# A change to a kernel

A Trainium2 kernel in raw Bass. Each change is traced through the code before it is run; then its result is given, and at the end why.

## The inputs

From the reference program:

~~~python
kernel_name = 'mk_macaron_d4_jaxref_r8_1ab274'
~~~

The reference program's inputs, by name, type and shape:

~~~text
L0_attn_x: float32 [1, 2048, 128]
L0_attn_w_qkv: float32 [128, 384]
L0_attn_w_out: float32 [128, 128]
L0_attn_pos_bias: float32 [44, 16]
L0_attn_scale_embed: float32 [44, 8]
L0_attn_if_gain: float32 [16]
L0_ffn_w_gate: float32 [352, 128]
L0_ffn_w_up: float32 [352, 128]
L0_ffn_w_down: float32 [128, 352]
L1_attn_wq: float32 [128, 128]
L1_attn_bq: float32 [128]
L1_attn_wk: float32 [128, 128]
L1_attn_bk: float32 [128]
L1_attn_wv: float32 [128, 128]
L1_attn_bv: float32 [128]
L1_attn_wo: float32 [128, 128]
L1_attn_bo: float32 [128]
L1_ffn_wqkv: float32 [2, 128, 1536]
L1_ffn_q_scale: float32 [2, 64]
L1_ffn_k_scale: float32 [2, 64]
L1_ffn_wo: float32 [2, 512, 128]
L1_ffn_ln_g: float32 [2, 128]
L1_ffn_ln_b: float32 [2, 128]
L1_ffn_w1: float32 [2, 128, 682]
L1_ffn_b1: float32 [2, 682]
L1_ffn_w2: float32 [2, 341, 128]
L1_ffn_b2: float32 [2, 128]
L2_attn_Wq: float32 [128, 128]
L2_attn_bq: float32 [128]
L2_attn_Wk: float32 [128, 128]
L2_attn_bk: float32 [128]
L2_attn_Wv: float32 [128, 128]
L2_attn_bv: float32 [128]
L2_attn_Wo: float32 [128, 128]
L2_attn_bo: float32 [128]
L2_ffn_w_router: float32 [8, 128]
L2_ffn_w1: float32 [128, 2048]
L2_ffn_w2: float32 [2048, 128]
L3_attn_Wq: float32 [128, 128]
L3_attn_bq: float32 [128]
L3_attn_Wk: float32 [128, 128]
L3_attn_bk: float32 [128]
L3_attn_Wv: float32 [128, 128]
L3_attn_bv: float32 [128]
L3_attn_Wp: float32 [128, 128]
L3_attn_bp: float32 [128]
L3_attn_rel_bias_table: float32 [32, 16]
L3_ffn_Wr: float32 [128, 8]
L3_ffn_br: float32 [8]
L3_ffn_W1: float32 [8, 128, 512]
L3_ffn_b1: float32 [8, 512]
L3_ffn_W2: float32 [8, 512, 128]
L3_ffn_b2: float32 [8, 128]
~~~

## The kernel

This version passes the check below. Parts that the changes do not touch are left out, as marked.

~~~python
from contextlib import ExitStack
import numpy as np
import concourse.bass as bass
from concourse import mybir
ALU = mybir.AluOpType
ACT = mybir.ActivationFunctionType
AXX = mybir.AxisListType.X
F32 = mybir.dt.float32
BF16 = mybir.dt.bfloat16
I32 = mybir.dt.int32
N = 2048
NT = 16
# ... lines 13 to 17 left out
SPLIT = 2.0 ** 22 + 1.0
ONES = float(np.frombuffer(np.array([0x3F803F80], np.uint32).tobytes(), np.float32)[0])
def const_arrays():
    f = np.float32
    c = {}
    ident = np.eye(128, dtype=f)
    shift = np.zeros((128, 128), f)
    shift[np.arange(127), np.arange(1, 128)] = 1
    carry = np.zeros((128, 128), f)
    carry[127, 0] = 1
    blk = (np.arange(128)[:, None] // 8 == np.arange(16)[None, :]).astype(f)
    blk8 = (np.arange(128)[:, None] // 8 == np.arange(128)[None, :] // 8).astype(f)
    c["c_mats"] = np.concatenate([ident, ident[::-1], shift, carry, blk, blk8], axis=1)
    sel = np.zeros((2, 3, 16, 2, 128), f)
    for k in range(2):
        for h in range(16):
            sel[k, :, h, k, 8 * h:8 * h + 8] = 1
    c["c_sel"] = sel.reshape(96, 256)
    t = np.arange(128)[:, None, None] + 128 * np.arange(2)[None, :, None]
    c["c_lmask"] = np.where(t < np.array(OFFS)[None, None, :], f(NEG), f(0)).astype(f).reshape(128, 2 * NJ)
    p = np.arange(128)[:, None]
    k = np.arange(192)[None, :] - 64
    d = p - k
    band = np.where((d >= 0) & (d <= 64), f(0), f(NEG)).astype(f)
    first = np.where(k < 0, f(NEG), band).astype(f)
    c["c_band"] = np.concatenate([band, first], axis=1)
    half = np.arange(0, 64, 2, dtype=f)
    inv = (f(1) / np.power(f(10000), half / f(64))).astype(f)
    fr = np.arange(N, dtype=f)[:, None] * inv[None, :]
    base = (half + f(0.4 * 64)) / f(1.4 * 64)
    power = (np.arange(N, dtype=f) - f(N // 2)) / f(32)
    sc = np.power(base[None, :], power[:, None]).astype(f)
    co, si = np.cos(fr), np.sin(fr)
    rt = np.stack([np.concatenate([co * sc, co * sc], 1), np.concatenate([-si * sc, si * sc], 1),
                   np.concatenate([co / sc, co / sc], 1), np.concatenate([-si / sc, si / sc], 1)], 1)
    c["c_rot"] = np.ascontiguousarray(rt.astype(f).reshape(NT, 128, 256).transpose(1, 0, 2)).reshape(128, NT * 256)
    idx = (f(np.pi / 2) * np.arange(1, N + 1, dtype=f) / f(N)).astype(f)
    scs = np.stack([np.sin(idx), np.cos(idx)], 1).astype(f)
    c["c_sc"] = np.ascontiguousarray(scs.reshape(NT, 128, 2).transpose(1, 0, 2)).reshape(128, 32)
    lt = (np.arange(8)[None, :] < np.arange(8)[:, None]).astype(f).reshape(1, 64)
    eye = np.eye(8, dtype=f).reshape(1, 64)
    c["c_lt"] = np.repeat(np.concatenate([lt, eye], 1), 128, 0)
# ... lines 60 to 65 stand in the diff
    hot = np.zeros((32, 2, 384), f)
    neg = np.zeros((16, 2, 384), f)
    for y in range(383):
        for v, dl in ((0, 255 - y), (1, y - 127)):
            if dl >= 0:
                hot[bucket[dl], v, y] += 1
                hot[31, v, y] -= 1
            else:
                neg[:, v, y] = NEG
    c["c_hot"] = hot.reshape(32, 768)
    c["c_neg"] = neg.reshape(16, 768)
    return c
class Queue:
    def __init__(self, sem):
        self.sem, self.count, self.items, self.waited = sem, 0, [], {}
    def wait(self, *tokens):
        for t in tokens:
            if not t:
                continue
            if isinstance(t, list):
                self.wait(*t)
            elif self.waited.get(t[0].num, 0) < t[1]:
                self.waited[t[0].num] = t[1]
                self.items.append(lambda e, t=t: e.wait_ge(t[0], t[1]))
    def do(self, fn, *tokens):
        self.wait(*tokens)
        self.count += 1
        self.items.append(lambda e: fn(e).then_inc(self.sem, 1))
        return (self.sem, self.count)
    def now(self):
        return (self.sem, self.count) if self.count else None
    def tt(self, o, a, b, op, *w):
        return self.do(lambda e: e.tensor_tensor(o, a, b, op), *w)
    def ts(self, o, a, s1, s2, op0, op1, *w):
# ... lines 100 to 102 left out
    def stt(self, o, a, s, b, op0, op1, *w):
        return self.do(lambda e: e.scalar_tensor_tensor(o, a, s, b, op0, op1), *w)
    def red(self, o, a, op, *w, neg=None, mag=None):
        return self.do(lambda e: e.tensor_reduce(o, a, AXX, op, negate=neg, apply_absolute_value=mag), *w)
    def copy(self, o, a, *w):
        return self.do(lambda e: e.tensor_copy(o, a), *w)
    def act(self, o, a, f, *w, bias=0.0, scale=1.0, acc=None):
        return self.do(lambda e: e.activation(o, a, f, bias=bias, scale=scale, accum_out=acc), *w)
    def fill(self, o, v, *w):
        return self.do(lambda e: e.memset(o, v), *w)
    def recip(self, o, a, *w):
        return self.do(lambda e: e.reciprocal(o, a), *w)
    def mm(self, parts, *w):
        def fn(e):
            for o, l, r, a, z in parts:
                last = e.matmul(o, l, r, start=a, stop=z, skip_group_check=True)
            return last
        return self.do(fn, *w)
    def tr(self, parts, ident, *w):
        def fn(e):
            for o, a in parts:
                k = a.shape[0]
                last = e.transpose(o, a, ident[0:k, 0:k])
            return last
        return self.do(fn, *w)
class DmaSem:
    def __init__(self, sem):
        self.sem, self.count = sem, 0
    def load(self, q, o, a, *w):
        q.wait(*w)
        self.count += 16
        q.items.append(lambda e: e.dma_start(o, a).then_inc(self.sem, 16))
        return (self.sem, self.count)
class Arena:
    def __init__(self, t, size):
        self.t, self.size, self.at = t, size, 0
    def f32(self, *shape, parts=128):
        n = int(np.prod(shape))
        a = self.t[0:parts, self.at:self.at + n]
        self.at += n + (n & 1)
        assert self.at <= self.size, ("arena", self.at, self.size)
        return shaped(a, shape)
    def bf16(self, *shape, parts=128):
        n = int(np.prod(shape))
        m = (n + 1) // 2
        a = self.t[0:parts, self.at:self.at + m].bitcast(BF16)
        self.at += m + (m & 1)
        assert self.at <= self.size, ("arena", self.at, self.size)
        return shaped(a[:, 0:n], shape)
def shaped(a, shape):
# ... lines 153 to 155 left out
    return a.rearrange("p (%s) -> p %s" % (" ".join(names), " ".join(names)),
                       **{x: s for x, s in zip(names[1:], shape[1:])})
def bc(a, shape, *at):
    for x in at:
        a = a.unsqueeze(x)
    return a.broadcast_to(list(shape))
class Prog:
    pass
def build(nc, I, out, scr):
    ctx = ExitStack()
    with ctx:
        def sb(name, n):
            return ctx.enter_context(nc.sbuf_tensor(name, [128, n], F32))
        def sem(name):
            return ctx.enter_context(nc.semaphore(name))
        g = Prog()
        g.I, g.scr = I, scr
        g.X = shaped(sb("X", 2048)[:, :], (NT, 128))
        g.XN = shaped(sb("XN", 2048)[:, :], (NT, 128))
        g.XT = sb("XT", 2052)
        g.C = sb("C", 128 * 4 + 16 + 128)
        g.identb = ctx.enter_context(nc.sbuf_tensor("identb", [128, 128], BF16))
        g.st = shaped(sb("st", 96)[:, :], (NT, 6))
        g.mv = shaped(sb("mv", 32)[:, :], (NT, 2))
        g.rs = sb("rs", 16)
        g.half = sb("halves", 16)
        g.wr = Arena(sb("WR", 4200), 4200)
        g.ar = Arena(sb("AR", 41500), 41500)
        ps = ctx.enter_context(nc.psum_tensor("ps", [128, 4096], F32))
        g.ps = ps
        g.bank = [ps[:, 512 * b:512 * b + 512] for b in range(8)]
        g.free = [None] * 8
        g.early = {}
        V, A, G, P, S = (Queue(sem(n)) for n in ("s_dve", "s_act", "s_pool", "s_pe", "s_sp"))
        g.V, g.A, g.G, g.P, g.S = V, A, G, P, S
        g.l0_ready = False
        g.d_x, g.d_c, g.d_w, g.d_out, g.d_scr, g.d_w2 = (
            DmaSem(sem(n)) for n in ("d_x", "d_c", "d_w", "d_out", "d_scr", "d_w2"))
        g.d_st = [DmaSem(sem("d_st%d" % i)) for i in range(2)]
        g.d_ms = [DmaSem(sem("d_ms%d" % i)) for i in range(4)]
        g.d_ps = [DmaSem(sem("d_ps%d" % i)) for i in range(4)]
# ... lines 197 to 199 left out
        g.ident, g.anti, g.shift, g.carry = (g.C[:, 128 * i:128 * i + 128] for i in range(4))
# ... lines 201 to 205 left out
        stages = [l0_ffn, l0_attn, l0_ffn, l1_ffn, l1_attn, l1_ffn,
# ... lines 207 to 212 left out
        S.wait(t, *[(d.sem, d.count) for d in [g.d_scr] + g.d_ps])
        block = ctx.enter_context(nc.Block())
        @block.vector
        def _(e):
# ... lines 217 to 219 left out
        def _(e):
# ... lines 221 to 223 left out
        def _(e):
# ... lines 225 to 227 left out
        def _(e):
# ... lines 229 to 231 left out
        def _(e):
# ... lines 233 to 235 left out
def barrier(g):
    tokens = [q.now() for q in (g.V, g.A, g.G, g.P)]
    for q in (g.V, g.A, g.G, g.P, g.S):
        q.wait(*tokens)
    g.free = [None] * 8
def statistics(g, src, c, *w):
    V, G = g.V, g.G
    ts = [V.do(lambda e, k=k: e.bn_stats(g.st[:, 4 * c + k, :], src[k]), *w) for k in range(4)]
    for k in range(4):
        t = V.do(lambda e, k=k: e.bn_aggr(g.mv[:, 4 * c + k, :], g.st[:, 4 * c + k, :]), ts[k])
    cols = slice(4 * c, 4 * c + 4)
# ... lines 247 to 266 left out
def turn(g, src, dst, ready, scale=None, bias=None, shifted=False, banks=(0, 1)):
    A, V, P = g.A, g.V, g.P
    out = []
    for c in range(4):
# ... lines 271 to 273 left out
        cols = slice(512 * c, 512 * c + 512)
# ... lines 275 to 286 left out
def quant(g, dst, src, ng, m, *w):
    V, G = g.V, g.G
# ... lines 289 to 292 left out
    t1 = V.ts(r, s, (1.0 / 6.0) * (1.0 + 2.0 ** -22), 1e-12, ALU.mult, ALU.max, t)
    ts = V.ts(s, s, 1.0 / 6.0, 1e-12, ALU.mult, ALU.max, t)
    t = V.recip(r, r, t1)
    t = V.tt(a, src, bc(r, sh, 2), ALU.mult, t)
    t2 = V.stt(b, a, SPLIT, a, ALU.mult, ALU.subtract, t)
    t3 = g.A.act(c, a, ACT.Abs, t)
    t3 = V.ts(ai, c, 1.0, None, ALU.is_lt, None, t3)
    t2 = V.stt(b, a, SPLIT, b, ALU.mult, ALU.subtract, t2)
# ... lines 301 to 303 left out
def l0_ffn(g):
    V, A, G, P, S = g.V, g.A, g.G, g.P, g.S
    ar = g.ar
    if not g.l0_ready:
        g.l0_ready = True
        g.wr.at = 0
        g.wgu = g.wr.f32(704)
        g.wdt = g.wr.f32(3, 128)
        W = ar.f32(1120)
# ... lines 313 to 335 left out
    tn = normalize(g, g.X, g.XN, g.t_x)
    tx = []
    for c in range(4):
        x4 = g.XN[:, 4 * c:4 * c + 4, :].rearrange("p a (b k) -> p (a b) k", k=16)
        mm = [z[:, 0:32] for z in m[0]]
        t = quant(g, x4, x4, 32, mm, tn[4 * c:4 * c + 4], V.now())
        tx += [t] * 4
    tT = turn(g, g.XN, g.XT, tx)
# ... lines 344 to 362 left out
    def down(c):
# ... lines 364 to 370 left out
        te = [g.free[6], g.free[7]]
        parts = []
# ... lines 373 to 379 left out
    def add(c):
# ... lines 381 to 391 left out
def l0_attn(g):
    V, A, G, P, S = g.V, g.A, g.G, g.P, g.S
    ar = g.ar
    I = g.I
    W = ar.f32(512)
# ... lines 397 to 406 left out
    NPR, LS, LT = 12, 4, 8
# ... lines 408 to 412 left out
    SM = ar.f32(4, NJ, 16)
    mx = ar.f32(4, 16)
    sm = ar.f32(4, 16)
    EP = ar.bf16(4, NJ, 3, 16)
# ... lines 417 to 424 left out
    tw = g.d_w.load(S, sel32, I["c_sel"])
# ... lines 426 to 434 left out
    tn = normalize(g, g.X, g.XN)
    tT = turn(g, g.XN, g.XT, tn)
    tq = []
    for c in range(4):
        for k, dst, o in ((0, QT, 0), (1, KT, PAD), (2, VT, PAD)):
# ... lines 440 to 445 left out
    g.free[2] = g.free[3] = [g.free[2], g.free[3]]
# ... lines 447 to 450 left out
    def score_steps(c):
# ... lines 452 to 459 left out
        def gather(j, first, last):
            gr, b = j // 8, j // 8 % 2
# ... lines 462 to 470 left out
        for gr in range(6):
# ... lines 472 to 480 left out
    def soft_steps(c):
# ... lines 482 to 504 left out
        def split(k):
            t = G.tt(SM[:, k, :, :], SM[:, k, :, :], EP[:, k, :, 0, :], ALU.subtract, tkn[k])
            t1 = A.act(EP[:, k, :, 1, :], SM[:, k, :, :], ACT.Copy, t)
# ... lines 508 to 528 left out
    def value_steps(c):
        pair = {}
        def spread(j):
            b = 5 + j % 2
            t = P.mm([(g.bank[b], sel[:, j % 2, :], ET[:, c % 2, j // 2, :], True, True)], tet[c, j // 2],
                     g.free[b], tsel)
            s = j % NPR
            o = PAD + 512 * c - OFFS[j]
            pair[j] = V.tt(PV[s], g.bank[b], VT[:, o:o + 512], ALU.mult, t, pvf[s], tv, tq[:c + 1])
            g.free[b] = pair[j]
            if j == NJ - 1:
                etf[c % 2] = t
            if j % 2:
                pair[j] = G.tt(PV[s - 1], PV[s - 1], PV[s], ALU.add, pair[j], pair[j - 1])
                pvf[s] = pair[j]
# ... lines 544 to 571 left out
    for _, k, i in order:
        lists[k][0][i]()
def l1_ffn(g):
    V, A, G, P, S = g.V, g.A, g.G, g.P, g.S
    ar = g.ar
    I = g.I
    tn = normalize(g, g.X, g.XN)
    band = ar.bf16(2, 192)
    b32 = ar.f32(2, 192)
    tb = g.d_b.load(S, b32, I["c_band"])
    tband = V.copy(band, b32, tb)
    mark = ar.at
    XF = g.XN
    tx = tn
    for l in range(2):
        ar.at = mark
        g.wr.at = 0
# ... lines 589 to 593 left out
        LG = g.wr.f32(2)
        B2 = g.wr.f32(128)
        QS = g.wr.f32(4, 64)
# ... lines 597 to 604 left out
        tw = g.d_w2.load(S, QS, I["h_qs"][l])
        KTA = ar.f32(4, 64 + 2048)
        rq = ar.f32(NT, 256)
        trot = [g.d_ms[c].load(S, rq[:, 4 * c:4 * c + 4, :],
                               I["c_rot"][:, 1024 * c:1024 * c + 1024].rearrange("p (a b) -> p a b", a=4))
                for c in range(4)]
        QK = ar.f32(3, 1024)
        T2 = ar.f32(1024)
        SQ = ar.f32(1024)
# ... lines 614 to 619 left out
        PB = ar.f32(3, 8, 192)
        PT = ar.f32(8, 128)
        PTP = ar.f32(8, 128, parts=64)
        OT = ar.f32(2, 4, 128)
        H2 = ar.f32(2, 4, 128)
        XC = ar.f32(4, 64)
        GS = ar.f32(2, 512)
        HT = ar.f32(2, 3, 512)
        tz = [V.fill(g.XT[64:128, 0:1], 0.0), G.fill(KTA[:, :, 0:64], 0.0), G.fill(VP[:, 7, :], 0.0)]
        tT = turn(g, XF, g.XT, tx, shifted=True)
# ... lines 630 to 636 left out
        last = {"t2": None, "sq": None, "s": None}
        qkr, tkt, tqt, trn, te, tp, tv, tpt, tot, tnb, tpr, trq, txo = ({} for _ in range(13))
# ... lines 639 to 660 left out
        def rotate(i):
# ... lines 662 to 664 left out
            for j in range(2):
                b, t, sq = tpr[i, j]
                src = g.bank[b].rearrange("p (h d) -> p h d", h=8)
# ... lines 668 to 674 left out
            tr = V.red(rn[:, r, :], SQ.rearrange("p (a b) -> p a b", b=64), ALU.add, tpr[i, 0][2], tpr[i, 1][2],
                       rnfree[r])
            last["sq"] = tr
            t1 = G.tt(QK[:, q2, :], QK[:, q2, :], T2, ALU.add, ta)
# ... lines 679 to 682 left out
            t2 = G.tt(ko, ko, bc(rn[:, r, 8:16], [128, 8, 64], 2), ALU.mult, t, t1)
# ... lines 684 to 734 left out
        def turn_weights(i, k):
# ... lines 736 to 744 left out
            g.free[b] = V.copy(PTP[:, 4 * k:4 * k + 4, :].rearrange("p a b -> p (a b)"),
                               g.bank[b][0:64, :], t, ptfree[0])
            tpt[i].append(g.free[b])
# ... lines 748 to 752 left out
        def values(i):
# ... lines 754 to 756 left out
            for n in range(16):
                h = n // 4 * 2 + n % 2
                o = g.bank[b][64 * (h % 2):64 * (h % 2) + 64, 128 * (h // 2):128 * (h // 2) + 128]
                if n % 4 < 2:
                    parts.append((o, VS[:, i % 7, 64 * h:64 * h + 64], PT[:, h, :], True, False))
                else:
                    parts.append((o, VP[:, vp, 64 * h:64 * h + 64], PTP[:, h, :], False, True))
            t = P.mm(parts, g.free[b], tpt[i], tv[i], tv.get(i - 1), tz)
            ptfree[0] = vfree[i % 7] = vpfree[vp] = t
            g.free[b] = tot[i] = A.act(OT[:, i % 2, :, :].rearrange("p a b -> p (a b)"), g.bank[b], ACT.Copy, t,
                                       otfree[i % 2])
        def outward(i):
            b = bank()
            t = P.mm([(g.bank[b][:, 0:128], OT[:, i % 2, k, :], WO[:, k, :], k == 0, k == 3) for k in range(4)],
                     tot[i], g.free[b])
            otfree[i % 2] = t
            g.free[b] = txo[i] = V.tt(XF[:, i, :], g.bank[b][:, 0:128], XF[:, i, :], ALU.add, t, tT)
        def shift(c):
            own = XF[:, 4 * c:4 * c + 4, :]
            to = [txo[i] for i in range(4 * c, 4 * c + 4)]
            txc[c] = G.copy(XC[:, c, :], XF[:, 4 * c + 3, 64:128], to)
            t1 = G.copy(H2[:, c % 2, :, 0:64], own[:, :, 0:64], to, h2free[c % 2])
            b = bank()
            o = g.bank[b][:, 0:256].rearrange("p (a b) -> p a b", b=64)
            parts = [(o, g.shift, own[:, :, 64:128], True, False),
                     (o[:, 1:4, :], g.carry, own[:, 0:3, 64:128], False, c == 0)]
            if c:
                parts.append((o[:, 0, :], g.carry, XC[:, c - 1, :], False, True))
            tm = P.mm(parts, to, g.free[b], txc.get(c - 1))
            g.free[b] = t = A.act(H2[:, c % 2, :, 64:128], o, ACT.Copy, tm, h2free[c % 2])
            tb2[c] = G.tt(own, own, bc(B2, [128, 4, 128], 1), ALU.add, tm, txc[c], t1, tw)
            four = [H2[:, c % 2, k, :] for k in range(4)]
            th2[c] = center(g, four, four, c, statistics(g, four, c, t, t1))
        def turn_h(c):
            b = bank()
            t = P.tr([(g.bank[b][:, 128 * k:128 * k + 128], H2[:, c % 2, k, :]) for k in range(4)], g.ident, th2[c],
                     g.free[b])
            h2free[c % 2] = t
            g.free[b] = txt[c] = A.act(g.XT[:, 512 * c:512 * c + 512], g.bank[b], ACT.Identity, t, scale=LG[:, 0:1],
                                       bias=LG[:, 1:2])
        def up(c):
            tht[c] = []
            rh = g.XT[:, 512 * c:512 * c + 512]
            for m in range(3):
                r, n = min(128, 341 - 128 * m), (3 * c + m) % 2
                b1, b0 = bank(), bank()
                t1 = P.mm([(g.bank[b1][0:r, :], W1[:, 341 + 128 * m:341 + 128 * m + r], rh, True, True)], txt[c],
                          g.free[b1])
                t0 = P.mm([(g.bank[b0][0:r, :], W1[:, 128 * m:128 * m + r], rh, True, True)], g.free[b0])
                t1 = A.act(GS[0:r, n, :], g.bank[b1][0:r, :], ACT.Gelu, t1, gsfree[n], bias=B1[0:r, 3 + m:4 + m])
                g.free[b1] = t1
                t = V.stt(HT[0:r, c % 2, m, :], g.bank[b0][0:r, :], B1[0:r, m:m + 1], GS[0:r, n, :],
                          ALU.add, ALU.mult, t0, t1, htfree[c % 2])
                g.free[b0] = gsfree[n] = t
                tht[c].append(t)
        def down(c):
# ... lines 813 to 816 left out
            for k in range(4):
                for m in range(3):
                    r = min(128, 341 - 128 * m)
                    parts.append((g.bank[b][:, 128 * k:128 * k + 128], HT[0:r, c % 2, m, 128 * k:128 * k + 128],
                                  W2[0:r, m, :], m == 0, m == 2))
            htfree[c % 2] = t = P.mm(parts, tht[c], g.free[b])
            xs = XF[:, 4 * c:4 * c + 4, :].rearrange("p a b -> p (a b)")
            g.free[b] = t = V.tt(xs, g.bank[b], xs, ALU.add, t, tb2[c])
            if l == 1:
                txn[c] = V.stt(g.X[:, 4 * c:4 * c + 4, :], XF[:, 4 * c:4 * c + 4, :], 0.5,
                               g.X[:, 4 * c:4 * c + 4, :], ALU.mult, ALU.add, t)
                if c == 3:
                    settled(g, 3, txn[3])
        order = ((proj_q, 0), (proj_k, 0), (rotate, 0), (scores, 3), (proj_v, 0), (divide, 4), (turn_k, 2),
                 (turn_q, 2), (exps0, 3), (values, 5), (exps1, 3), (outward, 6), (turn_weights0, 4), (exps2, 3),
                 (turn_weights1, 4))
        scale_rotation(0)
        for i in range(NT + 10):
            if i + 1 < NT:
                scale_rotation(i + 1)
            for step, lag in order:
                if 0 <= i - lag < NT:
                    step(i - lag)
            for step, lag in ((down, 13), (up, 12), (turn_h, 11), (shift, 10)):
                if i >= lag and (i - lag) % 4 == 0 and i - lag < NT:
                    step((i - lag) // 4)
        barrier(g)
        tx = [None] * 16
def attn8(g, pre, names, scale, causal):
    V, A, G, P, S = g.V, g.A, g.G, g.P, g.S
    ar = g.ar
    I = g.I
# ... lines 849 to 866 stand in the diff
    if causal:
# ... lines 868 to 890 stand in the diff
        g.d_b.load(S, hot, I["c_hot"])
        g.d_b.load(S, neg, I["c_neg"])
        t = g.d_b.load(S, tab, I["L3_attn_rel_bias_table"])
        t0 = P.mm([(g.bank[6][0:16, 0:384], tab, hot[:, 0:384], True, True)], t, g.free[6])
        t1 = P.mm([(g.bank[7][0:16, 0:384], tab, hot[:, 384:768], True, True)], g.free[7])
        t0 = V.tt(neg[:, 0:384], neg[:, 0:384], g.bank[6][0:16, 0:384], ALU.add, t0)
        t1 = V.tt(neg[:, 384:768], neg[:, 384:768], g.bank[7][0:16, 0:384], ALU.add, t1)
# ... lines 898 to 904 stand in the diff
                ap = bass.AP(src.tensor, src.offset + h * 768 + v * 384, [[1, 128], [1, 256]])
# ... lines 906 to 946 stand in the diff
            thb = A.act(HBB[:, 3, :, :], HB, ACT.Copy, tl)
            tl = load_bias(1, thb)
        elif n == 1:
            tl = A.act(HBB[:, 0, :, :], HB, ACT.Copy, tl)
            tl = V.tt(HB, HB, HBB[:, 0, :, :], ALU.subtract, tl)
# ... lines 952 to 1148 stand in the diff
        t = P.mm([(g.bank[b][:, 128 * k:128 * k + 128], g.XT[:, 512 * c + 128 * k:512 * c + 128 * k + 128], W[:, 3, :],
                   True, True) for k in range(4)], tT[c], g.free[b])
        xs = g.X[:, 4 * c:4 * c + 4, :].rearrange("p a b -> p (a b)")
        g.free[b] = V.tt(xs, g.bank[b], xs, ALU.add, t, tb)
        settled(g, c, g.free[b])
def l1_attn(g):
    attn8(g, "L1a_", ("wq", "wk", "wv", "wo"), 0.25, False)
def l3_attn(g):
    attn8(g, "L3a_", ("wq", "wk", "wv", "wo", "wqr", "wkr"), 8.0 ** -0.5, True)
def l2_attn(g):
    V, A, G, P, S = g.V, g.A, g.G, g.P, g.S
    ar = g.ar
    I = g.I
    W = ar.f32(4, 128)
    bq = ar.f32(2)
    bb = ar.f32(3, 128)
    sc = ar.f32(NT, 2)
    for k, n in enumerate(("wq", "wk", "wv", "wo")):
        g.d_w.load(S, W[:, k, :], I["L2a_" + n])
    g.d_w.load(S, bq, I["L2a_bq"])
    g.d_w.load(S, bb, I["L2a_bb"])
    tw = g.d_w.load(S, sc, I["c_sc"])
    QT = ar.f32(2048)
    KV = ar.f32(2, 256)
    VO = ar.f32(NT, 130)
    KS = ar.f32(NT, 2, 128)
    R4 = ar.f32(2, 144)
    T1 = ar.f32(2, 144)
    T3 = ar.f32(2, 144)
    tn = normalize(g, g.X, g.XN)
    tT = turn(g, g.XN, g.XT, tn)
    to = G.fill(VO[:, :, 128:130], 1.0)
    tq = []
    for c in range(4):
        b = 2 + c % 2
        t = P.mm([(g.bank[b], W[:, 0, :], g.XT[:, 512 * c:512 * c + 512], True, True)], tT[c], g.free[b], tw)
        g.free[b] = A.act(QT[:, 512 * c:512 * c + 512], g.bank[b], ACT.Relu, t, bias=bq[:, 0:1])
        tq.append(g.free[b])
    kvf = [None, None]
    tk = []
    for i in range(NT):
        b = 4 + i % 2
        t = P.mm([(g.bank[b][:, 0:256], g.XT[:, 128 * i:128 * i + 128],
                   W[:, 1:3, :].rearrange("p a b -> p (a b)"), True, True)], g.free[b], tT[i // 4])
        t1 = V.tt(KV[:, i % 2, 0:128], g.bank[b][:, 0:128], bb[:, 0, :], ALU.add, t, kvf[i % 2])
        t2 = V.tt(VO[:, i, 0:128], g.bank[b][:, 128:256], bb[:, 1, :], ALU.add)
        g.free[b] = t2
        for k in range(2):
            t = V.ts(KS[:, i, k, :], KV[:, i % 2, 0:128], 0.0, sc[:, i, k:k + 1], ALU.max, ALU.mult, t1)
        kvf[i % 2] = t
        tk += [t, t2]
    for k in range(2):
        t = P.mm([(g.bank[6 + k][:, 0:129], KS[:, i, k, :], VO[:, i, 0:129], i == 0, i == NT - 1) for i in range(NT)],
                 g.free[6 + k], tk, to)
        V.tt(R4[:, k, 0:128], g.bank[6 + k][:, 0:128], g.blk8, ALU.mult, t)
        g.free[6 + k] = tr4 = V.ts(R4[:, k, 128:144], g.blk, g.bank[6 + k][:, 128:129], None, ALU.mult, None)
    tf = [None, None]
    tao = []
    for i in range(NT):
        b = 2 + i % 2
        q = i % 2
        t = P.mm([(g.bank[b][:, 0:288], QT[:, 128 * i:128 * i + 128], R4.rearrange("p a b -> p (a b)"), True, True)],
                 g.free[b], tq, tr4)
        t = V.ts(T1[:, q, :], g.bank[b][:, 0:144], sc[:, i, 0:1], None, ALU.mult, None, t, tf[q])
        t = V.stt(T3[:, q, :], g.bank[b][:, 144:288], sc[:, i, 1:2], T1[:, q, :], ALU.mult, ALU.add, t)
        g.free[b] = t
        t = V.ts(T3[:, q, 128:144], T3[:, q, 128:144], 1e-4, None, ALU.max, None, t)
        t = V.recip(T3[:, q, 128:144], T3[:, q, 128:144], t)
        t = V.tt(g.XN[:, i, :].rearrange("p (h d) -> p h d", h=16), T3[:, q, 0:128].rearrange("p (h d) -> p h d", h=16),
                 bc(T3[:, q, 128:144], [128, 16, 8], 2), ALU.mult, t, tT)
        tf[q] = t
        tao.append(t)
    tb = G.tt(g.X, g.X, bc(bb[:, 2, :], [128, NT, 128], 1), ALU.add, tn, tw)
    g.P.wait(tk)
    tT = turn(g, g.XN, g.XT, tao)
    for c in range(4):
        b = 4 + c % 2
        t = P.mm([(g.bank[b][:, 128 * k:128 * k + 128], g.XT[:, 512 * c + 128 * k:512 * c + 128 * k + 128], W[:, 3, :],
                   True, True) for k in range(4)], tT[c], g.free[b])
        xs = g.X[:, 4 * c:4 * c + 4, :].rearrange("p a b -> p (a b)")
        g.free[b] = V.tt(xs, g.bank[b], xs, ALU.add, t, tb)
        settled(g, c, g.free[b])
def moe(g, nf, top2):
    V, A, G, P, S = g.V, g.A, g.G, g.P, g.S
    ar = g.ar
    I = g.I
# ... lines 1235 to 1239 left out
    LT = ar.f32(2, 8, 8)
    g.d_w.load(S, WR, I[pre + "wr"])
    g.d_w.load(S, BR, I[pre + "br"]) if not top2 else None
    tw = g.d_w.load(S, LT, I["c_lt"])
    if not top2:
# ... lines 1245 to 1247 left out
        g.d_w.load(S, B1, I[pre + "b1"])
        tw = g.d_w.load(S, B2, I[pre + "b2"])
# ... lines 1250 to 1256 left out
    BE = ar.f32(NT, 64)
    TM = ar.f32(NT, 64)
    tn = normalize(g, g.X, g.XN)
    tT = turn(g, g.XN, g.XT, tn)
# ... lines 1261 to 1267 left out
    g.free[2] = t
# ... lines 1269 to 1276 left out
    tm = TM.rearrange("p i (e j) -> p i e j", e=8)
    pe, pj = bc(L, s88, 3), bc(L, s88, 2)
    last = t
    for i in range(NT):
        t = V.tt(be[:, i], pj[:, i], pe[:, i], ALU.is_gt, last)
        t2 = V.tt(tm[:, i], pj[:, i], pe[:, i], ALU.is_equal)
    t = V.tt(TM, TM, bc(LT[:, 0, :, :].rearrange("p a b -> p (a b)"), [128, NT, 64], 1), ALU.mult, t2, tw)
    t = V.tt(BE, BE, TM, ALU.add, t)
    tr = V.red(L2.rearrange("p i e -> p (i e)"), BE.rearrange("p i (e j) -> p (i e) j", e=8), ALU.add, t)
# ... lines 1286 to 1291 left out
    else:
        t = V.tt(BE, BE, bc(LT[:, 1, :, :].rearrange("p a b -> p (a b)"), [128, NT, 64], 1), ALU.add, tr)
        for i in range(NT):
            t2 = V.tt(tm[:, i], be[:, i], pj[:, i], ALU.mult, t)
        t2 = V.red(BE[:, :, 0:8], TM.rearrange("p i (e j) -> p i e j", e=8), ALU.add, t2, t)
# ... lines 1297 to 1342 left out
    parts = []
# ... lines 1344 to 1354 left out
    g.free[b] = txs[4 * c + 3]
# ... lines 1356 to 1385 left out
    for pre, src, names, tr in (("L1a_", "L1_attn_", ("wq", "wk", "wv", "wo"), True),
                                ("L3a_", "L3_attn_", ("Wq", "Wk", "Wv", "Wp"), False),
                                ("L2a_", "L2_attn_", ("Wq", "Wk", "Wv", "Wo"), True)):
# ... lines 1389 to 1414 left out
def program(nc, arrays):
    named, I = {}, {}
    for name, v in arrays.items():
        named["in_" + name] = v
        I[name] = nc.dram_tensor("in_" + name, v.shape, mybir.dt.from_np(v.dtype), kind="ExternalInput").ap()
    out = nc.dram_tensor("out_0", (128, NT, 128), F32, kind="ExternalOutput").ap()
    scr = {"parts": nc.dram_tensor("scr_parts", (2, 3, 128, 2048), BF16, kind="Internal").ap(),
           "bias": nc.dram_tensor("scr_bias", (16, 768), F32, kind="Internal").ap()}
# ... lines 1423 to 1432 left out
~~~

## The check

Each version is built for the chip and then run in the instruction-level simulator with its race detector on. The run must end, and the outputs must be finite and agree with the reference within bounds. A version can fail by a data race, a semaphore race, a deadlock, NaN or inf, wrong values, a read of memory that it has not written, or a refusal by the build. The simulator fills memory that was never written with NaN and refuses most reads of bytes that still belong to an earlier tile.

## Change 1, to the kernel above

~~~diff
--- before.py
+++ after.py
@@ -60,6 +60,8 @@
     ang = np.arange(N, dtype=f)[None, :] * (f(1) / np.power(f(10000), np.arange(0, 8, 2, dtype=f) / f(8))).astype(f)[:, None]
     co, si = np.cos(ang).astype(f), np.sin(ang).astype(f)
     c["c_rot8"] = np.tile(np.stack([np.concatenate([co, co]), np.concatenate([-si, si])], 1), (16, 1, 1)).astype(f)
+    copy = np.arange(128) // 8 % 4
+    c["c_rep"] = np.stack([copy == 0, -1.0 * (copy >= 2), -1.0 * (copy % 2 == 1), copy > 0], 1).astype(f)
     n = np.arange(0, 256)
     big = 16 + (np.log(np.maximum(n, 1).astype(f) / f(16)) / f(np.log(8.0)) * f(16)).astype(np.int32)
     bucket = np.where(n < 16, n, np.minimum(big, 31))
@@ -849,18 +851,22 @@
     W = ar.f32(6 if causal else 4, 128)
     bqk = ar.f32(4 if causal else 2)
     bvb = ar.f32(2, 128)
+    MK = ar.f32(4)
     for k in range(len(names)):
         g.d_w.load(S, W[:, k, :], I[pre + names[k]])
     g.d_w.load(S, bqk, I[pre + "bqk"])
+    g.d_w.load(S, MK, I["c_rep"])
     tw = g.d_w.load(S, bvb, I[pre + "bvo"])
-    SK = ar.bf16(2, 2, 4, 2048)
+    slots = 2 if causal else 4
+    RC = ar.f32(2, 2048)
+    REP = ar.f32(4, 128)
+    QK = ar.f32(2, slots, 2048)
+    MQK = ar.bf16(2, slots, 2048)
+    HI = ar.bf16(4, 512)
     VV = ar.f32(NT, 16, 9)
     AO = g.XN
     MX = ar.f32(2, 4, 4, 4)
-    MN = ar.f32(2, 16)
-    MR = ar.f32(2, 16)
-    MP = ar.bf16(2, 3, 16)
-    MT = ar.bf16(2, 512)
+    MN = ar.f32(2, 4, 128)
     OT = ar.f32(2, 512)
     RD = ar.f32(2, 4, 4)
     thb = None
@@ -868,23 +874,20 @@
         HBB = ar.bf16(4, 16, 256)
         antib = ar.bf16(128)
         V.copy(antib, g.anti)
-    mark = ar.at
-    ring = 3 if causal else 4
-    F = ar.f32(ring, 512)
-    R = ar.f32(ring, 512)
-    CP = ar.bf16(ring, 3, 512)
-    if causal:
-        F2 = ar.f32(ring, 512)
+        F2 = ar.f32(2, 512)
         HB = ar.f32(16, 256)
         g.wr.at = 0
         ROT = g.wr.f32(2, 2048)
         trot = g.d_r.load(S, ROT, I["c_rot8"])
+    PB = HB.rearrange("p a b -> p (a b)").rearrange("p (a b) -> p a b", a=4) if causal else ar.f32(4, 1024)
+    tmn = G.fill(MN.rearrange("p a b c -> p (a b c)"), 0.0)
+    trep = None
+    for gr in range(4):
+        one = g.ident[:, 32 * gr:32 * gr + 32].rearrange("p (h d) -> p h d", h=4)
+        trep = G.copy(REP[:, gr, :].rearrange("p (h n d) -> p h n d", h=4, n=4), bc(one, [128, 4, 4, 8], 2))
+    tov = G.fill(VV[:, :, :, 8:9], 1.0) if not causal else None
     tn = normalize(g, g.X, g.XN)
     tT = turn(g, g.XN, g.XT, tn)
-    tones = []
-    for s in range(2):
-        for kind, v in ((1, ONES), (0, 0.0)):
-            tones.append(G.fill(SK[64:67, s, kind, :, :].rearrange("p a b -> p (a b)").bitcast(F32), v, G.now()))
     if causal:
         xn = VV.rearrange("p a b c -> p (a b c)")
         hot, neg, tab = xn[0:32, 0:768], xn[0:16, 768:1536], xn[0:32, 1536:1552]
@@ -898,7 +901,7 @@
         g.free[6], g.free[7] = t0, t1
         t = g.d_scr.load(S, g.scr["bias"], neg, t0, t1)
         S.wait(t)
-        tneg = t
+        tov = G.fill(VV[:, :, :, 8:9], 1.0, t)
         src = g.scr["bias"]
         def load_bias(v, t):
             for h in range(16):
@@ -906,41 +909,7 @@
                 tl = g.d_h.load(S, HB[:, h, :], ap, t)
             return tl
         tl = load_bias(0, None)
-    ff = [None] * ring
-    tscr = []
-    tf = {}
-    def project(m):
-        c, k = divmod(m, 2)
-        b, n = 2 + k, m % ring
-        cols = slice(512 * c, 512 * c + 512)
-        t = P.mm([(g.bank[b], W[:, k, :], g.XT[:, cols], True, True)], g.free[b], tT[c], tw)
-        t = A.act(F[:, n, :], g.bank[b], ACT.Identity, t, ff[n], bias=bqk[:, k:k + 1])
-        g.free[b] = t
-        if causal:
-            t2 = P.mm([(g.bank[b + 2], W[:, 4 + k, :], g.XT[:, cols], True, True)], g.free[b + 2])
-            t2 = A.act(F2[:, n, :], g.bank[b + 2], ACT.Identity, t2, ff[n], bias=bqk[:, 2 + k:3 + k])
-            g.free[b + 2] = t2
-            t = V.tt(F[:, n, :], F[:, n, :], ROT[:, 0, cols], ALU.mult, t, trot)
-            t2 = G.tt(F2[:, n, :], F2[:, n, :], ROT[:, 1, cols], ALU.mult, t2, trot, tones[-1])
-            t = [t, t2]
-        tf[m] = t
-    def part(m):
-        c, k = divmod(m, 2)
-        n = m % ring
-        t = tf[m]
-        if causal:
-            t = V.tt(F[:, n, :], F[:, n, :], F2[:, n, :], ALU.add, t)
-        t1 = A.act(CP[:, n, 0, :], F[:, n, :], ACT.Copy, t)
-        t = V.tt(R[:, n, :], F[:, n, :], CP[:, n, 0, :], ALU.subtract, t1)
-        tf[m] = t
-    def part2(m):
-        c, k = divmod(m, 2)
-        n = m % ring
-        t = A.act(CP[:, n, 1, :], R[:, n, :], ACT.Copy, tf[m])
-        t = V.tt(CP[:, n, 2, :], R[:, n, :], CP[:, n, 1, :], ALU.subtract, t)
-        ff[n] = g.d_ps[n].load(S, g.scr["parts"][k, :, :, 512 * c:512 * c + 512].rearrange("a p t -> p a t"),
-                               CP[:, n, :, :], t)
-        tscr.append(ff[n])
+        f2f = [None, None]
     def bias_part(n):
         nonlocal thb, tl
         if n == 0:
@@ -952,197 +921,236 @@
         else:
             tl = A.act(HBB[:, 1, :, :], HB, ACT.Copy, tl)
             thb = V.tt(HBB[:, 2, :, :], HB, HBB[:, 1, :, :], ALU.subtract, tl)
-    for m in range(10):
-        if causal and m in (3, 7, 9):
-            bias_part({3: 0, 7: 1, 9: 2}[m])
-        if m >= 2:
-            part2(m - 2)
-        if m < 8:
-            project(m)
-        if 1 <= m < 9:
-            part(m - 1)
-    tall = tscr[-ring:]
-    tov = G.fill(VV[:, :, :, 8:9], 1.0, G.now())
+    trc = {}
+    def compact(c, k):
+        b = 2 * k
+        cols = slice(512 * c, 512 * c + 512)
+        t = P.mm([(g.bank[b], W[:, k, :], g.XT[:, cols], True, True)], g.free[b], tT[c], tw)
+        if not causal:
+            g.free[b] = trc[c, k] = A.act(RC[:, k, cols], g.bank[b], ACT.Identity, t, bias=bqk[:, k:k + 1])
+            return
+        t2 = P.mm([(g.bank[b + 1], W[:, 4 + k, :], g.XT[:, cols], True, True)], g.free[b + 1])
+        g.free[b] = t = V.stt(RC[:, k, cols], g.bank[b], bqk[:, k:k + 1], ROT[:, 0, cols], ALU.add, ALU.mult, t, trot)
+        g.free[b + 1] = t2 = V.stt(F2[:, k, :], g.bank[b + 1], bqk[:, 2 + k:3 + k], ROT[:, 1, cols], ALU.add, ALU.mult,
+                                   t2, f2f[k])
+        trc[c, k] = f2f[k] = G.tt(RC[:, k, cols], RC[:, k, cols], F2[:, k, :], ALU.add, t, t2)
+    tsp = {}
+    hif = [None] * 4
+    nhi = [0]
+    skf = [None] * slots
+    def spread(gr, c, k, b):
+        s, x = gr % slots, nhi[0] % 4
+        nhi[0] += 1
+        cols = slice(512 * c, 512 * c + 512)
+        t = P.mm([(g.bank[b], REP[:, gr, :], RC[:, k, cols], True, True)], g.free[b], trc[c, k], trep)
+        if k:
+            A.act(QK[:, 1, s, cols], g.bank[b], ACT.Identity, t, tw, skf[s], scale=MK[:, 0:1], bias=MK[:, 3:4])
+        else:
+            A.act(QK[:, 0, s, cols], g.bank[b], ACT.Copy, t, tw, skf[s], scale=MK[:, 0:1])
+        t = A.act(HI[:, x, :], g.bank[b], ACT.Copy, hif[x])
+        g.free[b] = hif[x] = tsp[gr, c, k] = V.stt(MQK[:, k, s, cols], HI[:, x, :], MK[:, 1 + k:2 + k], g.bank[b],
+                                                   ALU.mult, ALU.add, t)
     tvv = []
     def project_v(i):
-        b = 4 + i % 2
+        b = 5 + i % 3
         t = P.mm([(g.bank[b][:, 0:128], g.XT[:, 128 * i:128 * i + 128], W[:, 2, :], True, True)], g.free[b], tT[i // 4])
         g.free[b] = V.tt(VV[:, i, :, 0:8], g.bank[b][:, 0:128].rearrange("p (h d) -> p h d", h=16),
-                         bvb[:, 0, :].rearrange("p (h d) -> p h d", h=16), ALU.add, t, tw)
+                         bvb[:, 0, :].rearrange("p (h d) -> p h d", h=16), ALU.add, t, tw, tov)
         tvv.append(g.free[b])
-    PAIRS = [(0, 0), (0, 1), (1, 0), (1, 1), (0, 2), (2, 0), (1, 2), (2, 1), (2, 2)]
-    tload = {}
-    skf = [None, None]
-    def load(gr):
-        s = gr % 2
-        S.wait(*tall, skf[s])
-        S.wait(tones[2 * s + 1])
-        for kind in range(2):
-            for n, pr in enumerate(PAIRS):
-                row = 8 * n if n < 8 else 67
-                src = g.scr["parts"][kind, pr[kind], 32 * gr:32 * gr + 32, :].rearrange("(h d) t -> d h t", d=8)
-                t = g.d_st[s].load(S, SK[row:row + 8, s, kind, :, :], src)
-        tload[gr] = [t, tones[2 * s + 1]] if gr < 2 else [
-            t, G.fill(SK[64:67, s, 0, :, :].rearrange("p a b -> p (a b)").bitcast(F32), 0.0, skf[s], G.now())]
-    PB = HB.rearrange("p a b -> p (a b)").rearrange("p (a b) -> p a b", a=4) if causal else ar.f32(4, 1024)
-    load(0)
-    for i in range(NT):
-        project_v(i)
-    load(1)
-    mxf, mpf, otf = [None] * 2, [None] * 2, [None] * 2
-    pbf = [thb] * 4
-    r1 = [0]
-    npb = [0]
-    tm = {}
-    tpv = {}
+    O = 4
     stages = [(gr, qc) for gr in range(4) for qc in range(4)]
-    def max_parts(n, st):
-        qc = stages[n][1]
-        i = 4 * qc + st % 4
-        keys = 128 * (i + 1) if causal else N
-        return [(n, st, kc) for kc in range((keys + 511) // 512)]
-    def max_step(n, st, kc):
+    last_kt = [4 * qc + 3 if causal else NT - 1 for gr, qc in stages]
+    mxf, mnf, otf = ([None] * 2 for _ in range(3))
+    pbf = [None] * 4
+    tm, te, tot, tmx = {}, {}, {}, {}
+    ring = [0]
+    def spare():
+        b = 5 + ring[0] % 3
+        ring[0] += 1
+        return b
+    def keys_of(n, st):
+        return 128 * (4 * stages[n][1] + st + 1) if causal else N
+    def low(n, kt):
+        return max(0, 128 * (kt - 4 * stages[n][1])) if causal else 0
+    def max_pair(n, half, st, kc):
         gr, qc = stages[n]
-        s = gr % 2
-        h, i = st // 4, 4 * qc + st % 4
-        keys = 128 * (i + 1) if causal else N
-        w = min(512, keys - 512 * kc)
-        b = 5 + r1[0] % 3
-        r1[0] += 1
-        near = []
-        if causal:
-            lo, hi = max(128 * (i - 1), 512 * kc), min(128 * (i + 1), 512 * kc + w)
-            if hi > lo:
-                near = [(g.bank[b][:, lo - 512 * kc:hi - 512 * kc], antib,
-                         HBB[:, 3, 4 * gr + h, lo - 128 * (i - 1):hi - 128 * (i - 1)], False, True)]
-        parts = [(g.bank[b][:, 0:w], SK[0:75, s, 0, h, 128 * i:128 * i + 128],
-                  SK[0:75, s, 1, h, 512 * kc:512 * kc + w], True, not near)]
-        t = P.mm(parts + near, g.free[b], tload[gr], thb)
-        g.free[b] = V.red(MX[:, n % 2, h, st % 4, kc:kc + 1], g.bank[b][:, 0:w], ALU.max, t, mxf[n % 2])
+        s, i = gr % slots, 4 * qc + st
+        w = min(512, keys_of(n, st) - 512 * kc)
+        lo, hi = max(128 * (i - 1), 512 * kc), min(128 * (i + 1), 512 * kc + w)
+        near = causal and hi > lo
+        out = []
+        for h in (2 * half, 2 * half + 1):
+            b = spare()
+            t = P.mm([(g.bank[b][:, 0:w], MQK[32 * h:32 * h + 32, 0, s, 128 * i:128 * i + 128],
+                       MQK[32 * h:32 * h + 32, 1, s, 512 * kc:512 * kc + w], True, not near)],
+                     g.free[b], tsp[gr, qc, 0], [tsp[gr, c, 1] for c in range((512 * kc + w + 511) // 512)])
+            bias = (g.bank[b][:, lo - 512 * kc:hi - 512 * kc], antib,
+                    HBB[:, 3, 4 * gr + h, lo - 128 * (i - 1):hi - 128 * (i - 1)], False, True) if near else None
+            out.append((n, h, st, kc, w, b, bias, t))
+        return out
+    def max_near(units):
+        parts = [u[6] for u in units if u[6]]
+        if parts:
+            P.mm(parts, thb)
+    def max_reduce(units, t=None):
+        for n, h, st, kc, w, b, _, own in units:
+            g.free[b] = V.red(MX[:, n % 2, h, st, kc:kc + 1], g.bank[b][:, 0:w], ALU.max, t or own, mxf[n % 2])
+    def max_close(n):
+        q, nk = n % 2, (stages[n][1] + 1 if causal else 4)
+        o = MN[:, q, :, 8:128:32].rearrange("p i h -> p h i")
+        tmx[n] = mxf[q] = V.red(o, MX[:, q, :, :, 0:nk], ALU.max, V.now(), mnf[q], tmn, neg=True)
     def max_rows(n):
         gr, qc = stages[n]
-        s = gr % 2
-        q = n % 2
-        last = V.now()
-        if causal:
-            nk = qc + 1
-        else:
-            nk = 4
-        mv = MX[:, q, :, :, 0:nk].rearrange("p h i k -> p (h i) k")
-        t = V.red(MN[:, q, :], mv, ALU.max, last, neg=True)
-        mxf[q] = t
-        t = V.copy(MP[:, q, 0, :], MN[:, q, :], t, mpf[q])
-        t = V.tt(MR[:, q, :], MN[:, q, :], MP[:, q, 0, :], ALU.subtract, t)
-        t = V.copy(MP[:, q, 1, :], MR[:, q, :], t)
-        t = V.tt(MP[:, q, 2, :], MR[:, q, :], MP[:, q, 1, :], ALU.subtract, t)
-        b = 5 + r1[0] % 3
-        r1[0] += 1
-        v = g.bank[b].bitcast(BF16)[0:12, 0:512]
-        mp = MP[:, q, :, :].rearrange("p a b -> p (a b)")
-        t = P.tr([(v[:, 128 * i:128 * i + 128], mp[:, i:48:4]) for i in range(4)], g.identb, t, g.free[b])
-        mpf[q] = t
-        t = V.copy(MT[0:12, q, :], v, t, mtf[q])
-        g.free[b] = t
-        for a in range(3):
-            tm[n] = g.d_ms[n % 4].load(S, SK[64 + a:65 + a, s, 0, :, 512 * qc:512 * qc + 512], MT[4 * a:4 * a + 4, q, :], t)
-        mtf[q] = tm[n]
-    mtf = [None, None]
-    O = 4
-    def exp_step(n, kt, us):
+        q, s, b = n % 2, gr % slots, spare()
+        mnf[q] = P.tr([(g.bank[b][:, 128 * i:128 * i + 128], MN[:, q, i, :]) for i in range(4)], g.ident, tmx[n], g.free[b])
+        x = QK[:, 0, s, 512 * qc:512 * qc + 512]
+        g.free[b] = tm[n] = V.tt(x, x, g.bank[b], ALU.add, mnf[q], tsp[gr, qc, 0])
+    def score_pair(n, kt, u):
         gr, qc = stages[n]
-        s = gr % 2
-        lo = 0
-        if causal:
-            if kt > 4 * qc + 3:
-                return
-            lo = max(0, 128 * (kt - 4 * qc))
-        w = 512 - lo
-        for u in us:
-            b = 2 * u
-            ts = []
-            for k in range(2):
-                h = 2 * u + k
-                o = g.bank[b + k][:, lo:512]
-                near = []
-                if causal:
-                    a, z = max(128 * kt, 512 * qc), min(128 * kt + 256, 512 * qc + 512)
-                    if z > a:
-                        near = [(g.bank[b + k][:, a - 512 * qc:z - 512 * qc], antib,
-                                 HBB[:, m, 4 * gr + h, a - 128 * kt:z - 128 * kt], False, m == 2)
-                                for m in range(3)]
-                ts.append(P.mm([(o, SK[0:75, s, 1, h, 128 * kt:128 * kt + 128],
-                                 SK[0:75, s, 0, h, 512 * qc + lo:512 * qc + 512], True, not near)] + near,
-                               g.free[b + k], tm[n], tload[gr], thb))
-            x = npb[0] % 4
-            npb[0] += 1
-            src = g.ps[:, 512 * b:512 * b + 1024].rearrange("p (a b) -> p a b", a=2)[:, :, lo:512]
-            dst = PB[:, x, :].rearrange("p (a b) -> p a b", a=2)[:, :, lo:512]
-            te = A.act(dst, src, ACT.Exp, ts, pbf[x], scale=scale)
-            g.free[b] = g.free[b + 1] = te
-            pend.append((n, kt, u, x, te, lo))
-    pend = []
-    def pv():
-        n, kt, u, x, te, lo = pend.pop(0)
-        gr, qc = stages[n]
-        last = (4 * qc + 3) if causal else NT - 1
+        s, lo, b = gr % slots, low(n, kt), 2 * u
+        near = []
+        a, z = max(128 * kt, 512 * qc), min(128 * kt + 256, 512 * qc + 512)
         parts = []
         for k in range(2):
             h = 2 * u + k
-            parts.append((g.bank[O][32 * h:32 * h + 9, lo:512], VV[:, kt, 4 * gr + h, :],
-                          PB[:, x, 512 * k + lo:512 * k + 512], kt == 0, kt == last))
-        t = P.mm(parts, te, g.free[O] if kt == 0 else None, tvv, tov)
-        pbf[x] = t
-        if kt == last and u == 1:
-            finish(n, t)
-    def finish(n, t):
+            parts.append((g.bank[b + k][:, lo:512], QK[32 * h:32 * h + 9, 1, s, 128 * kt:128 * kt + 128],
+                          QK[32 * h:32 * h + 9, 0, s, 512 * qc + lo:512 * qc + 512], True, not (causal and z > a)))
+            if causal and z > a:
+                near += [(g.bank[b + k][:, a - 512 * qc:z - 512 * qc], antib,
+                          HBB[:, m, 4 * gr + h, a - 128 * kt:z - 128 * kt], False, m == 2) for m in range(3)]
+        return P.mm(parts, g.free[b], g.free[b + 1], tm[n], tsp[gr, kt // 4, 1]), near
+    def exp_pair(n, kt, u, t):
+        b, x, lo = 2 * u, (2 * kt + u) % 4, low(n, kt)
+        src = g.ps[:, 512 * b:512 * b + 1024].rearrange("p (a b) -> p a b", a=2)[:, :, lo:512]
+        dst = PB[:, x, :].rearrange("p (a b) -> p a b", a=2)[:, :, lo:512]
+        te[n, kt, u] = g.free[b] = g.free[b + 1] = A.act(dst, src, ACT.Exp, t, pbf[x], thb, scale=scale)
+    def value_step(n, kt):
+        gr, lo = stages[n][0], low(n, kt)
+        x = 2 * kt % 4
+        parts = [(g.bank[O][32 * h:32 * h + 9, lo:512], VV[:, kt, 4 * gr + h, :],
+                  PB[:, x + h // 2, 512 * (h % 2) + lo:512 * (h % 2) + 512], kt == 0, kt == last_kt[n])
+                 for h in range(4)]
+        t = P.mm(parts, te[n, kt, 0], te[n, kt, 1], g.free[O] if kt == 0 else None, tvv, tov)
+        pbf[x] = pbf[x + 1] = t
+        if kt == last_kt[n]:
+            q = n % 2
+            if stages[n][1] == 3:
+                skf[gr % slots] = t
+            g.free[O] = tot[n] = A.act(OT[:, q, :], g.bank[O], ACT.Copy, t, otf[q])
+    def finish(n):
         gr, qc = stages[n]
-        q = n % 2
-        if qc == 3:
-            skf[gr % 2] = t
-        t = V.copy(OT[:, q, :], g.bank[O], t, otf[q])
-        g.free[O] = t
-        b = 5 + r1[0] % 3
-        r1[0] += 1
+        q, b = n % 2, spare()
         t = P.tr([(g.bank[b][:, 128 * k:128 * k + 128], OT[:, q, 128 * k:128 * k + 128]) for k in range(4)],
-                 g.ident, t, g.free[b])
+                 g.ident, tot[n], g.free[b])
         otf[q] = t
         v = g.bank[b].rearrange("p (i h d) -> p i h d", i=4, h=4)
         t = V.recip(RD[:, q, :, :], v[:, :, :, 8], t)
-        for i in range(4):
-            g.free[b] = V.tt(AO[:, 4 * qc + i, 32 * gr:32 * gr + 32].rearrange("p (h d) -> p h d", h=4),
-                             v[:, i, :, 0:8], bc(RD[:, q, i, :], [128, 4, 8], 2), ALU.mult, t)
-        if qc == 3 and gr + 2 < 4:
-            load(gr + 2)
+        g.free[b] = V.tt(AO[:, 4 * qc:4 * qc + 4, 32 * gr:32 * gr + 32].rearrange("p i (h d) -> p i h d", h=4),
+                         v[:, :, :, 0:8], bc(RD[:, q, :, :], [128, 4, 4, 8], 3), ALU.mult, t)
+    steps = [(n, kt) for n in range(16) for kt in range(last_kt[n] + 1)]
+    area = [(512 - low(n, kt)) / 512.0 for n, kt in steps]
+    begin, at = {}, 0.0
+    for (n, kt), a in zip(steps, area):
+        begin.setdefault(n, at)
+        at += a
+    units = [(n, st, kc) for n in range(16) for st in range(4) for kc in range((keys_of(n, st) + 511) // 512)]
+    full, cum = {}, 0.0
+    upto = []
+    for n, st, kc in units:
+        cum += min(512, keys_of(n, st) - 512 * kc) / 512.0
+        upto.append(cum)
+        full[n] = cum
+    MARGIN = 3.0
+    lead = max(full[n] - begin[n] for n in range(16)) + MARGIN
+    def target(p):
+        need = [(begin[n] - MARGIN, full[n]) for n in range(16)]
+        x = full[15]
+        for (p0, f0), (p1, f1) in zip(need, need[1:]):
+            if p < p1:
+                x = f0 + max(0.0, (p - p0) / (p1 - p0)) * (f1 - f0)
+                break
+        return max(x, min(p + lead, full[0] + 1.5 * p)) + 1e-6
+    done = [0, 0]
+    rows_due, fin_due = [], []
+    def next_pairs(half, limit, most):
+        out = []
+        while done[half] < len(units) and upto[done[half]] <= limit and len(out) < most:
+            n, st, kc = units[done[half]]
+            out += [(n, half, st, kc)]
+            done[half] += 1
+        return out
+    def closed():
+        k = min(done)
+        n = units[k][0] if k < len(units) else 16
+        while len(tmx) < n:
+            rows_due.append(len(tmx))
+            max_close(len(tmx))
+    extra = []
     V.fill(g.bank[O], 0.0, g.free[O])
     g.free[O] = V.now()
-    steps = [(n, kt, u) for n in range(16) for kt in range(4 * stages[n][1] + 4 if causal else 16) for u in range(2)]
-    ahead = []
-    at = 0.0
-    for n in range(16):
-        size = 2.0 * (4 * stages[n][1] + 4 if causal else 16)
-        items = [x for st in range(16) for x in max_parts(n, st)]
-        ahead += [(at + size * (k + 1) / len(items), max_step, x) for k, x in enumerate(items)]
-        at += size
-        ahead.append((at, max_rows, (n,)))
-    done = 0
-    def run_ahead(to):
-        nonlocal done
-        while done < len(ahead) and ahead[done][0] <= to:
-            ahead[done][1](*ahead[done][2])
-            done += 1
-    def lead(j):
-        return min(40, 9 + 2.75 * j if causal else 33 + j / 4)
-    run_ahead(lead(0))
-    for j, x in enumerate(steps):
-        exp_step(x[0], x[1], [x[2]])
-        run_ahead(lead(j) + j + 0.5)
-        if len(pend) > 2:
-            pv()
-        run_ahead(lead(j) + j + 1)
-    while pend:
-        pv()
+    for c in range(4):
+        for k in range(2):
+            compact(c, k)
+        if causal and c < 3:
+            bias_part(c)
+        if c >= 1:
+            spread(0, c - 1, 0, 1 if not causal else 5)
+            spread(0, c - 1, 1, 3 if not causal else 6)
+    spread(0, 3, 0, 1 if not causal else 5)
+    spread(0, 3, 1, 3 if not causal else 6)
+    for i in range(NT):
+        project_v(i)
+    todo = [(gr, c, k) for gr in range(1, slots) for c in range(4) for k in (1, 0)]
+    ne = 0
+    goal = target(0.0)
+    while upto[done[1]] <= goal:
+        for half in (0, 1):
+            for x in next_pairs(half, goal, 1):
+                u = max_pair(*x)
+                max_near(u)
+                max_reduce(u, P.now())
+        closed()
+        if rows_due:
+            max_rows(rows_due.pop(0))
+        if todo:
+            spread(*todo.pop(0), ne % 4)
+            ne += 1
+    while todo:
+        spread(*todo.pop(0), ne % 4)
+        ne += 1
+    p = 0.0
+    for j, (n, kt) in enumerate(steps):
+        goal = target(p + area[j])
+        for u in range(2):
+            t, near = score_pair(n, kt, u)
+            for x in next_pairs(1 - u, goal, 3):
+                pair = max_pair(*x)
+                max_near(pair)
+                max_reduce(pair, P.now() if causal else None)
+            if near:
+                P.mm(near, thb)
+            exp_pair(n, kt, u, P.now() if causal else t)
+        if rows_due:
+            max_rows(rows_due.pop(0))
+        closed()
+        if fin_due:
+            finish(fin_due.pop(0))
+        if j >= 1:
+            pn, pk = steps[j - 1]
+            value_step(pn, pk)
+            if pk == last_kt[pn]:
+                fin_due.append(pn)
+                if slots == 2 and stages[pn][1] == 3 and stages[pn][0] + 2 < 4:
+                    extra += [(stages[pn][0] + 2, c, k) for c in range(4) for k in (1, 0)]
+        if extra and j % 2:
+            spread(*extra.pop(0), spare())
+        p += area[j]
+    value_step(*steps[-1])
+    if fin_due:
+        finish(fin_due.pop(0))
+    finish(15)
     tao = [V.now()] * NT
-    tb = G.tt(g.X, g.X, bc(bvb[:, 1, :], [128, NT, 128], 1), ALU.add, tw, G.now())
+    tb = G.tt(g.X, g.X, bc(bvb[:, 1, :], [128, NT, 128], 1), ALU.add, tw, tn)
     tT = turn(g, AO, g.XT, tao)
     for c in range(4):
         b = 2 + c % 2
~~~

### Trace

1. The hunks in order.
 - `c_rep` is new, [128, 4].
 - Allocation: `MK`, `RC`, `REP`, `QK`, `MQK`, `HI` and a larger `MN` come in; `SK`, `MP`, `MT`, `MR`, `F`, `R`, `CP` go. `F2` shrinks to two slots and `PB` moves up.
 - The `tones` fills go; fills of `MN` and `VV` and copies to `REP` come.
 - `tneg` becomes a `tov` fill that waits for the store of `neg`.
 - `project/part/part2` and the DRAM round trip (`d_ps`, `d_st`) are replaced by `compact` and `spread`.
 - Max, score, exp, value and finish steps are rewritten over banks 0-3 (scores), 4 (`O`) and 5-7 (`spare`), with a new schedule.
 - The residual add waits on `tn` instead of `G.now()`.

2. Does it fit? Floats, not causal: W 512, bqk 2, bvb 256, MK 4, RC 4096, REP 512, QK 16384, MQK 8192, HI 1024, VV 2304, MX 128, MN 1024, OT 1024, RD 32, PB 4096. The sum is 39590, that is 158360 bytes, against 41500 floats or 166000 bytes, so 7640 bytes remain. Causal: 768+4+256+4+4096+512+8192+4096+1024+2304+128+1024+1024+32+8192+64+1024+4096 = 36840. Both printed totals fit; whether `normalize` allocates is left out.

3. Is the algebra right? `REP[:, gr]` copies identity column 32gr+8h+d to 32h+8n+d, so `spread` yields four copies n of each head's eight rows. For Q, `MK[:,1]` is -1 on copies 2 and 3; for K, `MK[:,2]` is -1 on copies 1 and 3. `HI*m + x` therefore stores hi or lo: the pairs are hi·hi, hi·lo, lo·hi, lo·lo, a sound approximate score for the max. In `QK`, copy 0 holds the fp32 values; the other rows are 0 for Q and 1 for K. Row 32h+8 then receives the negated max, and `32*h:32*h+9` contracts eight products plus 1·(-max). A small max error cancels against the ones column of `VV`.

4. Does -max reach row 32h+8? `max_close` writes `MN[:, q, :, 8:128:32]`, viewed as p h i to match `MX`'s h, i. Transposing `MN[:, q, i, :]` puts column 32h+8 on partition 32h+8, and the other columns are zero from `tmn`, which `max_close` waits for. The chunk count is ceil((4qc+st+1)/4) = qc+1 for every st, equal to `nk`, so each `MX` entry read was written.

5. Operand rules. `compact`'s and `spread`'s `stt` each have one PSUM input. GpSimd touches only `RC`, `F2`, `REP`, `MN`, `VV`, all SBUF. `ACT.Copy` with `scale=MK[:,0:1]` uses a per-partition scale with an immediate bias; the Trainium skill allows pointer scale on ACTIVATE. The K form needs a bias operand and uses Identity. Row starts 0/32/64/96 are those the skill's TensorE page lists. `finish` multiplies [128,4,4,8], three free dimensions; the skill's "three 3-D patterns" for tensor_tensor, with partitions counted apart, allows that. The old per-`i` loop leaves a small doubt over the builder.

6. Are `spread`'s discarded tokens a race? The first `A.act` into `QK` drops its token. The next `A.act` into `HI` has a higher count on the same semaphore, and `V.stt` waits for it, so `tsp` covers both. A and V never read the bank together because V waits on A. `HI[x]` reuse waits on `hif[x]`. `MK` arrives under `tw`, waited on A and reached by V through A.

7. Slot reuse in the causal version (slots 2). Group 2 overwrites slot 0. `skf[0]` is the PE token of the last value step of stage 3; the matmul reads of `QK` and `MQK` for group 0 are earlier in PE order, which the skill says complete in program order, and the add into `QK` in `max_rows` comes before score matmuls that wait on `tm[n]`. A waits on it and V follows A. Is it spread before the max steps look it up? Stage areas are 2.5, 6.5, 10.5, 14.5, and unit areas are the same, so `lead` is 17.5. Stages 0-3 take 40 steps; extras are appended at j=40 and popped at j=41, 43, ..., 55. Stage 8's first unit has upto 68.25, needing p+area of 50.75. Stage 6 starts at j=52 with p=43, so that is j=59. All eight spreads are in place. Group 3 repeats this at 81..95 against 99.

8. Is `tm[n]` set before `score_pair` looks it up? Causal `target(0)` is 9 + (0.5/6.5)·10.5 = 9.8; stage 1 ends at 9 and stage 2's third unit would pass it, so stages 0 and 1 close and both `max_rows` run. Stage 2 begins at p=9, its goal is met by p=6, about the fourth step of stage 1 (eight steps), and a cap of three units per half per step gives ample room. Not causal, `target(0)` is 19: stage 0 closes; stage 1's goal is met at p=13, three steps before 16. `rows_due` pops one step after closing.

9. Banks. `max_pair` takes two distinct spare banks, and `max_reduce` renews `g.free` before the next pair takes any. Scores hold banks 2u and 2u+1 until exp. With `near`, the group in those banks stays open across max matmuls, but these start only in banks 5-7, so no `has_written` bits of the open group are cleared. `near` follows a 32-row tile in the same bank with a 128-row tile, and exp and reduce wait on `P.now()`. The skill's row-tile collision concerns two disjoint tiles of one mode; here the two heads of a pair use separate banks, and a later pair's matmul waits on `g.free[b]`. Bank 4: four heads write separate quadrants, `kt == 0` covers all 512 columns because `low` is 0 there, and the other rows are filled with 0.

10. `PB` slots: kt even uses 0 and 1, kt odd 2 and 3, and each stage has an even step count. Value step j-1 is traced at step j, before exp at j+1 takes its slots, so `pbf` is current. In the causal version `PB` is `HB`; exp waits on `thb`, which after `bias_part(2)` follows the last read of `HB`. The `near` matmuls wait on `thb` too, and `antib` is an earlier V write.

11. `VV` in the causal version first holds `hot`, `neg`, `tab`. `tov` waits on the `neg` store, which waits on both V adds, which wait on both matmuls; `project_v` waits on `tov`. Closed.

12. Removed waits. The stores to the `parts` scratch and its loads are gone with their readers. The closing `S.wait` sees `d_ps` counts of zero if nothing else uses them, and `wait` skips a zero token. `G.tt(g.X, ...)` needs the reads of `X` by `normalize` finished, which `tn` gives. `AO` over `XN` is written after a later PE transpose than those of the first `turn`. `OT` reuse waits on `otf`, `MN` on `mnf`, `MX` on `mxf`; each is set at least one stage before.

13. No fault follows from the printed lines. The riskiest new access is the respread of slot 0 under a running pipeline, closed by `skf[gr % slots] = t` and the waits on `skf[s]`. What remains open is builder acceptance of the four-dimensional multiply in `finish` and of the mixed row tiles in one bank. The forecast is a pass.

Verdict before the run: it passes the check (chance of passing: 77 in 100).

### Result

The version passed the check. It also gave the right result on a Trainium2 chip.

## Why change 1 passed

A near version failed with a data race:

~~~text
RaceCondition: Single-core race (core 0)
WRITE(X) without proper synchronization with prior op READ(X) which is DVE instruction #1584, but this WRITE is only synchronized with DVE instructions through #1583.
Prior Instruction I-3020 : DVE TensorScalarPtr wait:S[s_pool]>=403 out=[dt.float32@XN_set:[[2048, 128], [1, 128]]] in=[dt.float32@X_set:[[2048, 128], [1, 128]], dt.float32@mv_set:[[32, 128], [1, 1]], dt.float32@rs_set:[[16, 128], [1, 1]]] op0=AluOpType.subtract reverse0=False op1=AluOpType.mult reverse1=False apply_transpose=False is_tensor_scalar_addr=False is_scalar_tensor_tensor=False is_tensor_tensor_scan=False negate_second_output=False  update:S[s_dve]++1
[cut]
~~~

From that version to this one:

~~~diff
--- before.py
+++ after.py
@@ -1019,5 +1019,5 @@
                 near += [(g.bank[b + k][:, a - 512 * qc:z - 512 * qc], antib,
                           HBB[:, m, 4 * gr + h, a - 128 * kt:z - 128 * kt], False, m == 2) for m in range(3)]
-        return P.mm(parts, g.free[b], tm[n], tsp[gr, kt // 4, 1]), near
+        return P.mm(parts, g.free[b], g.free[b + 1], tm[n], tsp[gr, kt // 4, 1]), near
     def exp_pair(n, kt, u, t):
         b, x, lo = 2 * u, (2 * kt + u) % 4, low(n, kt)
@@ -1151,5 +1151,5 @@
     finish(15)
     tao = [V.now()] * NT
-    tb = G.tt(g.X, g.X, bc(bvb[:, 1, :], [128, NT, 128], 1), ALU.add, tw, G.now())
+    tb = G.tt(g.X, g.X, bc(bvb[:, 1, :], [128, NT, 128], 1), ALU.add, tw, tn)
     tT = turn(g, AO, g.XT, tao)
     for c in range(4):
~~~

The weakest place is the residual add at the end of `attn8`, `tb = G.tt(g.X, g.X, ..., ALU.add, tw, tn)`. It overwrites `X` from Pool, while `normalize` reads `X` on DVE to make `XN`. Waiting on `tn` orders that write after those reads.

The near version waited on `tw, G.now()`. `G.now()` is only Pool's own latest token and says nothing of DVE. The run named a write of `X`, whose own instruction is cut from the message (of the two lines that differ, only this add writes `X`), against DVE instruction #1584, whose `out` is `XN_set` and whose `in` is `X_set`, `mv_set` and `rs_set`. The write was synchronized only through #1583.

The stage is likely `l1_attn`, since the message names none. Without `causal`, the printed code puts no Pool work between `normalize` and this add. With `causal`, `trc[c, k] = f2f[k] = G.tt(..., t, t2)` makes Pool wait for later DVE work.

The kernel before the change also wrote `tw, G.now()` and was safe. Its `load(gr)` for groups 2 and 3 ran a `G.fill` that waited for `skf[s]`, a PE token from after the score work. The change removes that fill, so the wait it carried had to be written out. The rule comes from the code and the message: a queue's own token orders another engine only through waits that the queue has already made.

The trace in hindsight. Step 12 decided it: "which `tn` gives". It did not note that the removed `G.fill` had carried this order, and step 13 ranked the slot 0 respread as riskiest instead. It rested on `normalize`, which is left out.

Step 8 is false at "stage 2's third unit would pass it". Stage 1 ends at 9 and stage 2's first unit reaches 10, already above 9.8; the third reaches 11.25. Its conclusion, that stages 0 and 1 close there, stands. Step 5 is false at "GpSimd touches only": Pool also reads `g.ident` in the copies to `REP`, and `X` and `bvb` in the residual add; these are SBUF too, so its conclusion stands.

The sums of step 2 and the schedule counts of step 7 recount correctly. The pass settles that the builder takes the four-dimensional multiply in `finish` and that the checker accepts the mixed row tiles; the separate chip run gave the right result.

To carry over. When a change removes instructions from one queue, list the waits they carried. Then check each later write on that queue that is guarded only by the queue's own `now()` token against other engines' reads of the same buffer.
